# Segmented cross-attention with per-segment softmax, output projection, bias and residual

A Trainium2 kernel in raw Bass, and a series of changes to it. Each change is traced through the code, then its result is given.

The kernel runs 128 batches in 32 groups of four; each batch has 128 queries and 128 context rows cut into four segments, each with its own key and value weights and its own softmax. SP issues every DMA, TensorE does the transposes and matmuls, ScalarE evacuates PSUM and takes exponentials, VectorE takes maxima, normalises and adds the residual, and Pool makes bf16 parts, merges segments and adds the bias. Queries and keys are split into three bf16 parts, stored to DRAM scratch and reloaded as six-slot stacks in `q_all` and `k_all`. The body for group g also carries the projection jobs of later groups, and at start-up raw weights and constants borrow buffers that the loop uses later. Counting semaphores alone order the engines.

## The inputs

The reference program's inputs, by name, type and shape:

~~~text
x: float32 [128, 128, 320]
ctx_2048: float32 [128, 128, 512]
L0_xattn_to_q_w: float32 [320, 320]
L0_xattn_to_k_w: float32 [512, 320]
L0_xattn_to_v_w: float32 [512, 320]
L0_xattn_to_k_object_w: float32 [512, 320]
L0_xattn_to_v_object_w: float32 [512, 320]
L0_xattn_to_k_others_w: float32 [512, 320]
L0_xattn_to_v_others_w: float32 [512, 320]
L0_xattn_to_k_ip_w: float32 [512, 320]
L0_xattn_to_v_ip_w: float32 [512, 320]
L0_xattn_to_out_w: float32 [320, 320]
L0_xattn_to_out_b: float32 [320]
~~~

## The kernel

This version passes the check below.

~~~python
import concourse.bass as bass
from concourse import mybir
from contextlib import ExitStack
B, S, T = 128, 128, 128
C, CA = 320, 512
H = 20
D = C // H
SEGS = [(0, 77), (77, 81), (81, 85), (85, 128)]
NSEG = len(SEGS)
SCALE = 1.0 / float(D) ** 0.5
P = 128
NB = 4
G = B // NB
QH = 4
NQ = H // QH
NPAIR = NB // 2
SLOTS = 6
Q_PART = [0, 0, 0, 1, 1, 2]
K_PART = [0, 1, 2, 0, 1, 0]
KS = SLOTS * D
HM = H // 2
WS = 24
RM = 2 * NSEG
W = D + 1
CK = CA // P
MKV = 2 * C // P
CT = C - 2 * P
SMALL = [1, 2]
LARGE = [0, 3]
SA, SE = SEGS[SMALL[0]][0], SEGS[SMALL[-1]][1]
NSM = SE - SA
WIDE = {0: (0, SA + SA % 2), 3: (SE - SE % 2, T)}
JOBS = ([("ctx", b) for b in range(NB)] + [("kv", m) for m in range(MKV)] + [("x", b) for b in range(NB)]
        + [("q", m) for m in range(3)] + [("v", b) for b in range(NB)])
JOB_AT = [33, 35, 37, 39] + [1, 3, 5, 7, 8] + [9, 11, 13, 14] + [16, 18, 20] + [22, 24, 26, 28]
EARLY = NB
NJ = len(JOBS)
SMALL_JOBS = len(SMALL) * (NB + MKV)
SPLITS = [("kv", 0), ("kv", 1), ("kv", 2), ("q", 0), ("q", 1), ("q", 2)]
NSP = len(SPLITS)
PR = 3
OT_AT, Y_AT = [2, 3, 3, 3], [3, 4, 4, 4]
MT_AT = 4
MAX_AT = [0, 0, 1, 2, 3]
def job_no(kind, i):
    return JOBS.index((kind, i))
def jobs_at(g, pos, half):
    found = [(g + 2 if n < EARLY else g + 1, n) for n in range(NJ) if JOB_AT[n] == 2 * pos + half]
    return [(gg, n) for gg, n in found if not isinstance(gg, int) or gg < G]
def jobs_before(g, n):
    return SMALL_JOBS + g * NJ + n
def v_seg_pieces():
    pieces = []
    for s, (a, e) in enumerate(SEGS):
        while a < e:
            n = e - a if e - a < 16 else 16 * ((e - a) // 16)
            pieces.append((s, a, n))
            a += n
    return pieces
N_VD = len(v_seg_pieces())
VR = (H - 1) * W + WS + 1
def split_rows(n):
    return CT if SPLITS[n][1] == 2 else P
def xattn_kernel(nc: bass.Bass, x, ctx_in, wq, wk, wv, wko, wvo, wkt, wvt, wki, wvi, wo, bo, shift_rows, out):
    fp32 = mybir.dt.float32
    fp32r = mybir.dt.float32r
    bf16 = mybir.dt.bfloat16
    ALU = mybir.AluOpType
    ACT = mybir.ActivationFunctionType
    AX = mybir.AxisListType
    q_scr = nc.dram_tensor("q_scratch", [G, 3, C, NB * S], bf16, kind="Internal").ap()
    k_scr = nc.dram_tensor("k_scratch", [G, 3, C, NB * T], bf16, kind="Internal").ap()
    small_scr = nc.dram_tensor("small_scratch", [G, P, MKV * NB * NSM], fp32, kind="Internal").ap()
    with ExitStack() as stack:
        def sb(name, shape, dt=fp32):
            return stack.enter_context(nc.sbuf_tensor(name, shape, dt))
        def bank(name):
            return stack.enter_context(nc.psum_tensor(name, [P, 512], fp32))
        def sem(name):
            return stack.enter_context(nc.semaphore(name))
        x_in = sb("x_in", [P, NB, C])
        x_park = sb("x_park", [P, C])
        x_res = sb("x_res", [P, NB, C])
        c_in = sb("c_in", [P, NB, CA])
        aT = [sb(f"aT{i}", [P, CK, NB, S], fp32r) for i in range(2)]
        vT = sb("vT", [P, 3, NB, T])
        w_kv = [sb(f"w_kv{i}", [P, len(LARGE), CK, 2 * C], fp32r) for i in range(2)]
        w_q = [sb(f"w_q{i}", [P, 3, 3 * P], fp32r) for i in range(2)]
        w_o = [sb(f"w_o{i}", [P, 3, C], fp32r) for i in range(2)]
        small = sb("small", [P, MKV, NB, NSM])
        bias = sb("bias", [P, C])
        ident = sb("ident", [P, P])
        zero = sb("zero", [P, 1])
        ident_b = sb("ident_b", [P, P], bf16)
        shift_w = sb("shift_w", [P, HM, T], bf16)
        parts = sb("parts", [P, PR, 3, NB * S], bf16)
        rest = sb("rest", [P, 2, NB * S])
        shift_f = rest[0:HM * RM, :, :].rearrange("p a n -> p (a n)")[:, 0:HM // 2 * T]
        q_all = sb("q_all", [P, NPAIR * H * 2 * S], bf16)
        k_all = sb("k_all", [P, NPAIR * H * 2 * T], bf16)
        q_st, k_st = ([t[:, i * H * 2 * S:(i + 1) * H * 2 * S].rearrange("p (h b n) -> p h b n", h=H, b=2)
                       for i in range(NPAIR)] for t in (q_all, k_all))
        m_seg = sb("m_seg", [P, H, NSEG])
        nm = sb("nm", [P, H, 2, NSEG], bf16)
        mT = sb("mT", [P, 2, 2, S], bf16)
        pT = sb("pT", [P, 2, QH, S])
        v_new = sb("v_new", [P, NPAIR, 2, H, W])
        v_all = sb("v_all", [P, NPAIR * 2 * NSEG * VR])
        v_seg = [v_all[:, i * 2 * NSEG * VR:(i + 1) * 2 * NSEG * VR]
                 .rearrange("p (b a w) -> p b a w", b=2, a=NSEG) for i in range(NPAIR)]
        rl = sb("rl", [P, QH, NSEG, 1])
        o_seg = sb("o_seg", [P, 2, NSEG, H, D])
        o = sb("o", [P, C])
        oT = [sb(f"oT{i}", [P, 3, S], fp32r) for i in range(2)]
        y = sb("y", [P, 2, C])
        w_small = q_all[:, :].bitcast(fp32).rearrange("p (s k c) -> p s k c", s=len(SMALL), k=CK)
        w_large = k_all[:, :].bitcast(fp32).rearrange("p (s k c) -> p s k c", s=len(LARGE), k=CK)
        parts_flat = parts[:, :, :, :].rearrange("p r a n -> p (r a n)").bitcast(fp32)
        wq_raw = parts_flat[:, 0:3 * C].rearrange("p (k c) -> p k c", k=3)
        wo_raw = parts_flat[:, 3 * C:6 * C].rearrange("p (k c) -> p k c", k=3)
        small_all = v_all[:, 0:G * MKV * NB * NSM].rearrange("p (g m b t) -> p g m b t", g=G, m=MKV, b=NB)
        o_seg_flat = o_seg[:, :, :, :, :].rearrange("p b a h d -> p (b a h d)")
        cT_small = o_seg_flat[:, 0:CK * NB * P].rearrange("p (k t b) -> p k t b", k=CK, t=NB)
        max_ps = [bank(f"max_ps{i}") for i in range(2)]
        sc_ps = [bank(f"sc_ps{i}") for i in range(2)]
        pv_ps = [bank(f"pv_ps{i}") for i in range(2)]
        job_ps = bank("job_ps")
        tail_ps = bank("tail_ps")
        mT_ps = max_ps[1][:, :].bitcast(bf16)
        w_loaded = sem("w_loaded")
        w_small_loaded = sem("w_small_loaded")
        consts_made = sem("consts_made")
        shift_loaded = sem("shift_loaded")
        consts_cast = sem("consts_cast")
        x_loaded = sem("x_loaded")
        c_loaded = sem("c_loaded")
        w_hi_made = sem("w_hi_made")
        w_lo_made = sem("w_lo_made")
        hi_made = sem("hi_made")
        oT_hi_made = sem("oT_hi_made")
        small_stored = sem("small_stored")
        small_loaded = sem("small_loaded")
        pads_made = sem("pads_made")
        v_cleared = sem("v_cleared")
        job_filled = sem("job_filled")
        job_freed = sem("job_freed")
        part1_made = sem("part1_made")
        part2_made = sem("part2_made")
        part3_made = sem("part3_made")
        parts_stored = [sem(f"parts_stored{i}") for i in range(PR)]
        q_tail_loaded = sem("q_tail_loaded")
        stack_loaded = [sem(f"stack_loaded{i}") for i in range(NPAIR)]
        v_seg_loaded = [sem(f"v_seg_loaded{i}") for i in range(NPAIR)]
        max_filled = sem("max_filled")
        max_reduced = sem("max_reduced")
        nm_hi_made = sem("nm_hi_made")
        nm_made = sem("nm_made")
        mT_filled = sem("mT_filled")
        mT_copied = sem("mT_copied")
        sc_filled = sem("sc_filled")
        exp_done = sem("exp_done")
        pv_filled = sem("pv_filled")
        rl_made = sem("rl_made")
        normalised = sem("normalised")
        o_two_made = sem("o_two_made")
        o_made = sem("o_made")
        oT_filled = sem("oT_filled")
        oT_copied = sem("oT_copied")
        y_filled = sem("y_filled")
        y_made = sem("y_made")
        x_res_made = sem("x_res_made")
        x_parked = sem("x_parked")
        v_head_copied = sem("v_head_copied")
        y_stored = [sem(f"y_stored{i}") for i in range(2)]
        block = stack.enter_context(nc.Block())
        def after(eng, s, value):
            if not isinstance(value, int) or value > 0:
                eng.wait_ge(s, value)
        def groups(eng, body):
            body(0)
            with eng.Fori(1, G - 2) as g:
                body(g)
            body(G - 2)
            body(G - 1)
        def is_last(g):
            return isinstance(g, int) and g == G - 1
        HQ = 2 * P // D
        CASTS = 2
        HC = HM // CASTS
        FIRST_PS = [job_ps, tail_ps]
        FIRST_JOBS = [(0, n) for n in range(NJ)] + [(1, n) for n in range(EARLY)]
        seg_w = [(wk, wv), (wko, wvo), (wkt, wvt), (wki, wvi)]
        N_W = 2 * len(LARGE) + 2 * 2 + 1
        W_SPLITS = [(w_large, [t[:, :, :, :] for t in w_kv]),
                    (wq_raw[:, 0:2, :], [t[:, 0:2, 0:C] for t in w_q]),
                    (wq_raw[P - CT:P, 2, :], [t[P - CT:P, 2, 0:C] for t in w_q]),
                    (wo_raw[:, 0:2, :], [t[:, 0:2, :] for t in w_o]),
                    (wo_raw[P - CT:P, 2, :], [t[P - CT:P, 2, :] for t in w_o])]
        @block.sync
        def _(sp):
            def load_c(g):
                sp.wait_ge(job_filled, SMALL_JOBS - MKV if isinstance(g, int) and g == 0 else jobs_before(g - 1, NB))
                sp.dma_start(c_in[:, :, :], ctx_in[bass.ts(g, NB)].rearrange("b t c -> t b c")).then_inc(c_loaded, 16)
            def load_small(g):
                if not (isinstance(g, int) and g == 0):
                    sp.wait_ge(job_filled, jobs_before(g - 1, NB + MKV))
                sp.dma_start(small[:, :, :, :].rearrange("p m b t -> p (m b t)"), small_scr[g]).then_inc(small_loaded, 16)
            def load_x(g):
                sp.dma_start(x_in[:, :, :], x[bass.ts(g, NB)].rearrange("b s c -> s b c")).then_inc(x_loaded, 16)
            def store_parts(g, n):
                kind, m = SPLITS[n]
                r = split_rows(n)
                scr = q_scr if kind == "q" else k_scr
                sp.wait_ge(part3_made, g * NSP + n + 1)
                sp.dma_start(scr[g, :, m * P:m * P + r, :].rearrange("a c n -> c a n"),
                             parts[0:r, n % PR, :, :]).then_inc(parts_stored[n % PR], 16)
            def load_stack(g, h, st, scr, part, stored, h0, h1, loaded):
                for i in range(PR):
                    sp.wait_ge(parts_stored[i], (g * (NSP // PR) + (stored + PR - 1 - i) // PR) * 16)
                after(sp, sc_filled, (g * NB + 2 * h + 2 - NB) * NQ)
                for i in range(SLOTS):
                    sp.dma_start(st[h][i * D:(i + 1) * D, h0:h1, :, :].rearrange("d h b n -> d h (b n)"),
                                 scr[g, part[i], h0 * D:h1 * D, h * 2 * S:(h + 1) * 2 * S]
                                 .rearrange("(h d) n -> d h n", d=D)).then_inc(loaded, 16)
            def load_k(g, h):
                load_stack(g, h, k_st, k_scr, K_PART, 3, 0, H, stack_loaded[h])
            def load_q(g, h):
                load_stack(g, h, q_st, q_scr, Q_PART, NSP, 0, H, stack_loaded[h])
            def load_q_head(g):
                load_stack(g, 0, q_st, q_scr, Q_PART, NSP - 1, 0, HQ, stack_loaded[0])
            def load_q_tail(g):
                load_stack(g, 0, q_st, q_scr, Q_PART, NSP, HQ, H, q_tail_loaded)
            def load_v_seg(g, h):
                sp.wait_ge(v_cleared, 1)
                sp.wait_ge(job_freed, jobs_before(g, job_no("v", 2 * h + 1) + 1))
                after(sp, pv_filled, (g * NB + 2 * h + 2 - NB) * NQ)
                for s, a, n in v_seg_pieces():
                    sp.dma_start(v_seg[h][a:a + n, :, s, 0:H * W],
                                 v_new[a:a + n, h, :, :, :].rearrange("t b h w -> t b (h w)"))\
                      .then_inc(v_seg_loaded[h], 16)
            def store_y(b, parity):
                sp.wait_ge(y_made, b + 1)
                sp.dma_start(out[b], y[:, parity, :]).then_inc(y_stored[parity], 16)
            def load_small_c(i):
                a, e = SEGS[SMALL[i]]
                after(sp, job_filled, i * (NB + MKV) - MKV)
                sp.dma_start(c_in[:, :, :], ctx_in[:, a:e, :]).then_inc(c_loaded, 16)
            def load_w(w_raw, segs):
                for i, s in enumerate(segs):
                    loaded = w_small_loaded if segs is SMALL else w_loaded
                    for at, w in zip((0, C), seg_w[s]):
                        sp.dma_start(w_raw[:, i, :, at:at + C], w.rearrange("(k p) c -> p k c", p=P)).then_inc(loaded, 16)
            def load_shifts(n):
                after(sp, consts_cast, n)
                sp.dma_start(shift_f, shift_rows[:, n * HC * T:(n + 1) * HC * T]).then_inc(shift_loaded, 16)
            load_small_c(0)
            load_w(w_small, SMALL)
            load_w(w_large, LARGE)
            for w_sb, w in ((wq_raw, wq), (wo_raw, wo)):
                sp.dma_start(w_sb[:, 0:2, :], w[0:2 * P, :].rearrange("(k p) c -> p k c", p=P)).then_inc(w_loaded, 16)
                sp.dma_start(w_sb[P - CT:P, 2, :], w[2 * P:C, :]).then_inc(w_loaded, 16)
            sp.dma_start(bias[:, :], bo.rearrange("(a c) -> a c", a=1).broadcast_to((P, C))).then_inc(w_loaded, 16)
            load_x(0)
            load_shifts(0)
            load_small_c(1)
            load_c(0)
            load_shifts(1)
            sp.wait_ge(job_freed, SMALL_JOBS)
            sp.dma_start(small_scr.rearrange("g p n -> p g n"),
                         small_all.rearrange("p g m b t -> p g (m b t)")).then_inc(small_stored, 16)
            sp.wait_ge(small_stored, 16)
            load_small(0)
            for n in range(3):
                store_parts(0, n)
            load_c(1)
            load_k(0, 0)
            for n in range(3, NSP):
                store_parts(0, n)
            load_q_head(0)
            load_q_tail(0)
            load_small(1)
            load_v_seg(0, 0)
            def body(g):
                begun = not (isinstance(g, int) and g == 0)
                more = not is_last(g)
                load_k(g, 1)
                load_q(g, 1)
                if more:
                    sp.wait_ge(x_res_made, (g + 1) * NB - 1)
                    sp.wait_ge(x_parked, g + 1)
                    load_x(g + 1)
                load_v_seg(g, 1)
                if not (isinstance(g, int) and g >= G - 2):
                    load_c(g + 2)
                if begun:
                    store_y(g * NB - 2, 0)
                if more:
                    for n in range(2):
                        store_parts(g + 1, n)
                if begun:
                    store_y(g * NB - 1, 1)
                if more:
                    store_parts(g + 1, 2)
                    if not (isinstance(g, int) and g == G - 2):
                        load_small(g + 2)
                    store_parts(g + 1, 3)
                store_y(g * NB, 0)
                if more:
                    store_parts(g + 1, 4)
                    load_k(g + 1, 0)
                    load_q_head(g + 1)
                    store_parts(g + 1, 5)
                    load_q_tail(g + 1)
                store_y(g * NB + 1, 1)
                if more:
                    load_v_seg(g + 1, 0)
            body(0)
            with sp.Fori(1, G - 2) as g:
                body(g)
            body(G - 2)
            body(G - 1)
            store_y(B - 2, 0)
            store_y(B - 1, 1)
            for i in range(2):
                sp.wait_ge(y_stored[i], 16 * B // 2)
        @block.gpsimd
        def _(pool):
            pool.memset(ident[:, :], 0.0).then_inc(consts_made, 1)
            pool.memset(ident_b[:, :], 0.0).then_inc(consts_made, 1)
            for t in w_q:
                pool.memset(t[:, :, C:3 * P].bitcast(fp32), 0.0).then_inc(consts_made, 1)
            pool.memset(v_new[:, :, :, :, :], 1.0).then_inc(consts_made, 1)
            pool.memset(zero[:, :], 0.0).then_inc(consts_made, 1)
            pool.memset(mT[:, :, :, :], 0.0).then_inc(consts_made, 1)
            pool.memset(shift_w[:, :, :], 0.0).then_inc(consts_made, 1)
            pool.wait_ge(consts_made, 8)
            for m in (ident, ident_b):
                pool.affine_select(out=m[:, :], in_=m[:, :], compare_op=ALU.not_equal, fill=1.0, base=0,
                                   pattern=[[-1, P]], channel_multiplier=1).then_inc(consts_made, 1)
            def split(g, n):
                r = split_rows(n)
                kind, m = SPLITS[n]
                src, dst = rest[0:r, n % 2, :], parts[0:r, n % PR, :, :]
                pool.wait_ge(job_freed, jobs_before(g, job_no(kind, m) + 1))
                after(pool, parts_stored[n % PR], (g * (NSP // PR) + n // PR) * 16)
                pool.tensor_tensor(dst[:, 1, :], src, zero[0:r, :].broadcast_to((r, NB * S)), ALU.add)\
                    .then_inc(part2_made, 1)
                pool.wait_ge(part2_made, g * NSP + n + 1)
                pool.tensor_tensor(dst[:, 2, :], src, dst[:, 1, :], ALU.subtract).then_inc(part3_made, 1)
            def add_bias(g, s):
                if s < NB - 1:
                    pool.wait_ge(x_loaded, (g + 1) * 16)
                else:
                    pool.wait_ge(x_parked, g + 1)
                after(pool, y_made, g * NB + s + 1 - NB)
                pool.tensor_tensor(x_res[:, s, :], x_in[:, s, :] if s < NB - 1 else x_park[:, :], bias[:, :], ALU.add)\
                    .then_inc(x_res_made, 1)
            def park(g):
                pool.wait_ge(x_loaded, (g + 1) * 16)
                after(pool, x_res_made, g * NB)
                pool.tensor_tensor(x_park[:, :], x_in[:, NB - 1, :], zero[:, :].broadcast_to((P, C)), ALU.add)\
                    .then_inc(x_parked, 1)
            def merge(b, parity):
                pool.wait_ge(normalised, (b + 1) * NQ)
                v = o_seg[:, parity, :, :, :].rearrange("p a h d -> p a (h d)")
                pool.tensor_tensor(v[:, 0:2, :], v[:, 0:2, :], v[:, 2:4, :], ALU.add).then_inc(o_two_made, 1)
                pool.wait_ge(o_two_made, b + 1)
                after(pool, oT_filled, b)
                pool.tensor_tensor(o[:, :], v[:, 0, :], v[:, 1, :], ALU.add).then_inc(o_made, 1)
            for n, (raw, w_parts) in enumerate(W_SPLITS):
                pool.wait_ge(w_hi_made, n + 1)
                after(pool, w_lo_made, n)
                pool.tensor_tensor(w_parts[1], raw, w_parts[0].bitcast(fp32), ALU.subtract).then_inc(w_lo_made, 1)
            pool.wait_ge(w_lo_made, len(W_SPLITS))
            for i, t in enumerate((k_all, q_all)):
                if i:
                    pool.wait_ge(job_filled, SMALL_JOBS)
                pool.memset(t[KS:P, :], 0.0).then_inc(pads_made, 1)
                pool.wait_ge(pads_made, i + 1)
            pool.wait_ge(w_loaded, 16 * N_W)
            for n in range(3):
                split(0, n)
            pool.wait_ge(small_stored, 16)
            pool.memset(v_all[:, :], 0.0).then_inc(v_cleared, 1)
            for n in range(3, NSP):
                split(0, n)
            for s in range(2):
                add_bias(0, s)
            def body(g):
                for s in range(NB):
                    b = g * NB + s
                    if s == 0:
                        add_bias(g, 2)
                        park(g)
                    if s == 1:
                        add_bias(g, 3)
                    if s != 2 and (s or not (isinstance(g, int) and g == 0)):
                        merge(b - 1, (s - 1) % 2)
                    if not is_last(g):
                        for n in range(NSP):
                            if JOB_AT[job_no(*SPLITS[n])] // (2 * NQ) == s:
                                split(g + 1, n)
                    if s == 2:
                        merge(b - 1, (s - 1) % 2)
                    if s >= 2 and not is_last(g):
                        add_bias(g + 1, s - 2)
            groups(pool, body)
            merge(B - 1, 1)
        @block.scalar
        def _(act):
            def evacuate(g, n, job_ps=job_ps):
                kind, i = JOBS[n]
                act.wait_ge(job_filled, jobs_before(g, n + 1))
                if kind == "v" or (kind == "kv" and i > 2):
                    act.wait_ge(job_freed, jobs_before(g, n))
                if kind == "ctx":
                    act.activation(aT[0][:, :, i, :], job_ps[:, :].rearrange("p (k t) -> p k t", k=CK), ACT.Copy)\
                       .then_inc(hi_made, 1)
                elif kind == "x":
                    act.activation(aT[0][:, 0:3, i, :], job_ps[:, 0:3 * S].rearrange("p (k t) -> p k t", k=3), ACT.Copy)\
                       .then_inc(hi_made, 1)
                elif kind == "v":
                    if i % 2 == 0:
                        after(act, v_seg_loaded[i // 2], g * 16 * N_VD)
                    if isinstance(g, int) and g == 0:
                        act.wait_ge(consts_made, 10)
                    act.activation(v_new[:, i // 2, i % 2, :, 0:D], job_ps[:, 0:C].rearrange("p (h d) -> p h d", d=D),
                                   ACT.Copy).then_inc(job_freed, 1)
                elif kind == "kv" and i > 2:
                    act.activation(vT[:, i - 2, :, :], job_ps[:, :].rearrange("p (b t) -> p b t", b=NB), ACT.Copy)\
                       .then_inc(job_freed, 1)
                else:
                    if (kind, i) == ("kv", 2):
                        act.activation(vT[CT:P, 0, :, :], job_ps[CT:P, :].rearrange("p (b t) -> p b t", b=NB), ACT.Copy)\
                           .then_inc(v_head_copied, 1)
                    m = SPLITS.index((kind, i))
                    r = split_rows(m)
                    after(act, parts_stored[m % PR], (g * (NSP // PR) + m // PR) * 16)
                    act.activation(parts[0:r, m % PR, 0, :], job_ps[0:r, :], ACT.Copy).then_inc(part1_made, 1)
            def copy_mT(b, parity):
                act.wait_ge(mT_filled, b + 1)
                after(act, sc_filled, (b - 1) * NQ)
                act.activation(mT[0:HM * RM, parity, :, :], mT_ps[0:HM * RM, 0:2 * S].rearrange("p (a s) -> p a s", a=2),
                               ACT.Copy).then_inc(mT_copied, 1)
            act.wait_ge(consts_made, 10)
            act.wait_ge(w_loaded, 16 * N_W)
            for raw, w_parts in W_SPLITS:
                act.activation(w_parts[0], raw, ACT.Copy).then_inc(w_hi_made, 1)
            act.wait_ge(w_lo_made, len(W_SPLITS))
            for i, (g, n) in enumerate(FIRST_JOBS):
                evacuate(g, n, FIRST_PS[i % 2])
            copy_mT(0, 0)
            def body(g):
                for s in range(NB):
                    b = g * NB + s
                    for j in range(NQ):
                        if j == MT_AT and not (is_last(g) and s == NB - 1):
                            copy_mT(b + 1, (s + 1) % 2)
                        for gg, i in jobs_at(g, s * NQ + j, 0):
                            evacuate(gg, i)
                        n = b * NQ + j
                        act.wait_ge(sc_filled, n + 1)
                        after(act, pv_filled, n - 1)
                        act.activation(pT[:, (s * NQ + j) % 2, :, :],
                                       sc_ps[(s * NQ + j) % 2][:, :].rearrange("p (h s) -> p h s", h=QH),
                                       ACT.Exp, scale=SCALE).then_inc(exp_done, 1)
                        for gg, i in jobs_at(g, s * NQ + j, 1):
                            evacuate(gg, i)
                        if j == OT_AT[s] and (s or not (isinstance(g, int) and g == 0)):
                            copy_oT(b - 1)
            def copy_oT(b):
                act.wait_ge(oT_filled, b + 1)
                after(act, y_filled, b)
                act.activation(oT[0][:, :, :], tail_ps[:, 0:3 * S].rearrange("p (k s) -> p k s", k=3), ACT.Copy)\
                   .then_inc(oT_hi_made, 1)
            groups(act, body)
            copy_oT(B - 1)
        @block.vector
        def _(dve):
            def reduce_max(b, j):
                dve.wait_ge(max_filled, b * NQ + j + 1)
                sc = max_ps[j % 2][:, :].rearrange("p (h t) -> p h t", h=QH)
                hs = slice(j * QH, (j + 1) * QH)
                for s, (a, e) in enumerate(SEGS):
                    last = dve.tensor_reduce(m_seg[:, hs, s:s + 1], sc[:, :, a:e], axis=AX.X, op=ALU.max)
                last.then_inc(max_reduced, 1)
            def negate(b):
                dve.wait_ge(max_reduced, (b + 1) * NQ)
                after(dve, mT_filled, b)
                dve.tensor_scalar(nm[:, :, 0, :], m_seg[:, :, :], -1.0, None, ALU.mult).then_inc(nm_hi_made, 1)
                dve.wait_ge(nm_hi_made, b + 1)
                dve.scalar_tensor_tensor(out=nm[:, :, 1, :], in0=m_seg[:, :, :], scalar=-1.0, in1=nm[:, :, 0, :],
                                         op0=ALU.mult, op1=ALU.subtract).then_inc(nm_made, 1)
            def subtract_part(g, n, job_ps=job_ps):
                kind, m = SPLITS[n]
                r = split_rows(n)
                dve.wait_ge(part1_made, g * NSP + n + 1)
                after(dve, part3_made, g * NSP + n - 1)
                dve.tensor_tensor(rest[0:r, n % 2, :], job_ps[0:r, :], parts[0:r, n % PR, 0, :], ALU.subtract)\
                   .then_inc(job_freed, 1)
            def normalise(n, i, s, j):
                dve.wait_ge(pv_filled, n + 1)
                pv = pv_ps[i][:, 0:QH * NSEG * WS].rearrange("p (h a w) -> p h a w", h=QH, a=NSEG)
                after(dve, normalised, n)
                dve.reciprocal(rl[:, :, :, :], pv[:, :, :, D:W]).then_inc(rl_made, 1)
                dve.wait_ge(rl_made, n + 1)
                if j == 0:
                    after(dve, o_made, (n - NQ) // NQ if isinstance(n, int) else merged_before[0])
                dve.tensor_tensor(o_seg[:, s % 2, :, j * QH:(j + 1) * QH, :].rearrange("p a h d -> p h a d"),
                                  pv[:, :, :, 0:D], rl[:, :, :, :].broadcast_to((P, QH, NSEG, D)), ALU.mult)\
                   .then_inc(normalised, 1)
            merged_before = [0]
            def subtract_hi(g, n, job_ps=job_ps):
                kind, i = JOBS[n]
                nk = CK if kind == "ctx" else 3
                dve.wait_ge(hi_made, g * 2 * NB + (i if kind == "ctx" else NB + i) + 1)
                dve.tensor_tensor(aT[1][:, 0:nk, i, :], job_ps[:, 0:nk * S].rearrange("p (k t) -> p k t", k=nk),
                                  aT[0][:, 0:nk, i, :].bitcast(fp32), ALU.subtract).then_inc(job_freed, 1)
            def subtract_oT(b):
                dve.wait_ge(oT_hi_made, b + 1)
                dve.tensor_tensor(oT[1][:, :, :], tail_ps[:, 0:3 * S].rearrange("p (k s) -> p k s", k=3),
                                  oT[0][:, :, :].bitcast(fp32), ALU.subtract).then_inc(oT_copied, 1)
            def dve_job(g, n, job_ps=job_ps):
                if JOBS[n][0] in ("ctx", "x"):
                    subtract_hi(g, n, job_ps)
                elif JOBS[n] in SPLITS:
                    subtract_part(g, SPLITS.index(JOBS[n]), job_ps)
            def add_residual(g, s, b):
                dve.wait_ge(y_filled, b + 1)
                dve.wait_ge(x_res_made, b + 1)
                after(dve, y_stored[s % 2], (g * (NB // 2) + s // 2) * 16)
                dve.tensor_tensor(y[:, s % 2, :], tail_ps[:, 0:C], x_res[:, s, :], ALU.add).then_inc(y_made, 1)
            def cast_shifts(n):
                dve.wait_ge(shift_loaded, 16 * (n + 1))
                dve.tensor_copy(shift_w[0:HM * RM, HC * n:HC * (n + 1), :], shift_f.rearrange("p (h t) -> p h t", h=HC))\
                   .then_inc(consts_cast, 1)
            dve.wait_ge(consts_made, 10)
            for i in range(len(SMALL)):
                for n in range(NB + MKV):
                    m = i * (NB + MKV) + n
                    ps = FIRST_PS[m % 2]
                    dve.wait_ge(job_filled, m + 1)
                    if n < NB:
                        dve.tensor_copy(cT_small[:, :, n, :], ps[:, :].rearrange("p (k b) -> p k b", k=CK))\
                           .then_inc(job_freed, 1)
                    else:
                        k = SEGS[SMALL[i]][0] - SA
                        dve.tensor_copy(small_all[:, :, n - NB, :, k:k + NB].rearrange("p g b t -> p t g b"),
                                        ps[:, :].rearrange("p (t g b) -> p t g b", t=NB, g=G)).then_inc(job_freed, 1)
                    if n == NB:
                        cast_shifts(i)
            for i, (g, n) in enumerate(FIRST_JOBS):
                dve_job(g, n, FIRST_PS[i % 2])
            for j in range(NQ):
                reduce_max(0, j)
            negate(0)
            def body(g):
                for s in range(NB):
                    b = g * NB + s
                    for j in range(NQ):
                        nxt = not (is_last(g) and s == NB - 1)
                        if nxt:
                            for jj in range(NQ):
                                if MAX_AT[jj] == j:
                                    reduce_max(b + 1, jj)
                            if MAX_AT[NQ - 1] == j:
                                negate(b + 1)
                        for half in range(2):
                            for gg, i in jobs_at(g, s * NQ + j, half):
                                dve_job(gg, i)
                        if s or j or not (isinstance(g, int) and g == 0):
                            q = s * NQ + j - 1
                            merged_before[0] = b - 1
                            ss, jj = divmod(q % (NB * NQ), NQ)
                            normalise(b * NQ + j - 1, q % 2, ss, jj)
                        if j == OT_AT[s] and (s or not (isinstance(g, int) and g == 0)):
                            subtract_oT(b - 1)
                        if j == Y_AT[s] and (s or not (isinstance(g, int) and g == 0)):
                            pg = g if s else g - 1
                            add_residual(pg, (s - 1) % NB, b - 1)
            groups(dve, body)
            normalise(B * NQ - 1, 1, NB - 1, NQ - 1)
            subtract_oT(B - 1)
            add_residual(G - 1, NB - 1, B - 1)
        @block.tensor
        def _(pe):
            PASSES = ((0, 0), (0, 1), (1, 0))
            def passes(dst, pairs):
                last = None
                for i, (w, m) in enumerate(pairs):
                    for a, c in PASSES:
                        last = pe.matmul(dst, w[a], m[c], start=(i == 0 and (a, c) == PASSES[0]),
                                         stop=(i == len(pairs) - 1 and (a, c) == PASSES[-1]))
                return last
            def small_job(i, n):
                m = i * (NB + MKV) + n
                job_ps = FIRST_PS[m % 2]
                after(pe, job_freed, m if n == NB else m - 1)
                if n < NB:
                    if n == 0:
                        pe.wait_ge(c_loaded, (i + 1) * 16)
                    for k in range(CK):
                        last = pe.transpose(job_ps[:, k * P:(k + 1) * P], c_in[:, n, k * P:(k + 1) * P], ident[:, :])
                else:
                    m = n - NB
                    if i == 0 and m == 0:
                        pe.wait_ge(w_small_loaded, 16 * 2 * len(SMALL))
                    for k in range(CK):
                        last = pe.matmul(job_ps[:, :], w_small[:, i, k, m * P:(m + 1) * P],
                                         cT_small[:, k, :, :].rearrange("p t b -> p (t b)"),
                                         start=(k == 0), stop=(k == CK - 1))
                last.then_inc(job_filled, 1)
            def job(g, n, job_ps=job_ps, others=0):
                kind, i = JOBS[n]
                pe.wait_ge(job_freed, jobs_before(g, n) - (0 if (kind, i) in (("kv", 0), ("q", 0)) else others))
                if kind == "ctx":
                    if i == 0:
                        pe.wait_ge(c_loaded, (len(SMALL) + g + 1) * 16)
                    for k in range(CK):
                        last = pe.transpose(job_ps[:, k * T:(k + 1) * T], c_in[:, i, k * P:(k + 1) * P], ident[:, :])
                elif kind == "x":
                    if i == 0:
                        pe.wait_ge(x_loaded, (g + 1) * 16)
                    for k, at in enumerate((0, P, C - P)):
                        last = pe.transpose(job_ps[:, k * S:(k + 1) * S], x_in[:, i, at:at + P], ident[:, :])
                elif kind == "kv":
                    ps = job_ps[:, :].rearrange("p (b t) -> p b t", b=NB)
                    for l, s in enumerate(LARGE):
                        a, e = WIDE[s]
                        passes(ps[:, :, a:e], [([w[:, l, k, i * P:(i + 1) * P] for w in w_kv],
                                                [t[:, k, :, a:e] for t in aT]) for k in range(CK)])
                    if i == 0:
                        pe.wait_ge(small_loaded, (g + 1) * 16)
                    last = pe.matmul(ps[:, :, SA:SE], ident[:, :], small[:, i, :, :], start=True, stop=True)
                elif kind == "q":
                    last = passes(job_ps[:, :], [([w[f:P, k, i * P:(i + 1) * P] for w in w_q],
                                                  [t[f:P, k, :, :].rearrange("p b s -> p (b s)") for t in aT])
                                                 for k, f in enumerate((0, 0, P - CT))])
                else:
                    for k in range(1, 3):
                        pe.transpose(job_ps[:, CT + (k - 1) * P:CT + k * P], vT[:, k, i, :], ident[:, :])
                    last = pe.transpose(job_ps[:, 0:CT], vT[CT:P, 0, i, :], ident[CT:P, CT:P])
                last.then_inc(job_filled, 1)
            def max_scores(g, s, b, j):
                if j == 0 and s % 2 == 0:
                    pe.wait_ge(stack_loaded[s // 2], (g + 1) * 16 * 2 * SLOTS)
                if j == HQ // QH and s == 0:
                    pe.wait_ge(q_tail_loaded, (g + 1) * 16 * SLOTS)
                if j == 1:
                    after(pe, mT_copied, b)
                elif j == 0:
                    after(pe, max_reduced, b * NQ)
                else:
                    pe.wait_ge(max_reduced, b * NQ + j - 1)
                for h in range(QH):
                    hh = j * QH + h
                    last = pe.matmul(max_ps[j % 2][:, h * T:(h + 1) * T], q_st[s // 2][:, hh, s % 2, :],
                                     k_st[s // 2][:, hh, s % 2, :], start=True, stop=True)
                last.then_inc(max_filled, 1)
            def transpose_shifts(b):
                pe.wait_ge(nm_made, b + 1)
                v = nm[:, :, :, :].rearrange("p (a h) r s -> p a (h r s)", a=2)
                for a in range(2):
                    last = pe.transpose(mT_ps[0:HM * RM, a * S:(a + 1) * S], v[:, a, :], ident_b[:, :])
                last.then_inc(mT_filled, 1)
            def scores(s, b, j):
                i = (s * NQ + j) % 2
                if j == 0:
                    pe.wait_ge(mT_copied, b + 1)
                after(pe, exp_done, b * NQ + j - 1)
                for h in range(QH):
                    hh = j * QH + h
                    dst = sc_ps[i][:, h * S:(h + 1) * S]
                    pe.matmul(dst, k_st[s // 2][:, hh, s % 2, :], q_st[s // 2][:, hh, s % 2, :], start=True, stop=False)
                    last = pe.matmul(dst, shift_w[:, hh % HM, :], mT[:, s % 2, hh // HM, :], start=False, stop=True)
                last.then_inc(sc_filled, 1)
            def values(g, s, j, n):
                i = (s * NQ + j) % 2
                pe.wait_ge(exp_done, n + 1)
                if j == 0 and s % 2 == 0:
                    pe.wait_ge(v_seg_loaded[s // 2], (g + 1) * 16 * N_VD)
                after(pe, normalised, n - 1)
                for h in range(QH):
                    hh = j * QH + h
                    last = pe.matmul(pv_ps[i][:, h * NSEG * WS:(h + 1) * NSEG * WS], pT[:, i, h, :],
                                     v_seg[s // 2][:, s % 2, :, hh * W:hh * W + WS], start=True, stop=True)
                last.then_inc(pv_filled, 1)
            def transpose_o(b):
                pe.wait_ge(o_made, b + 1)
                after(pe, y_made, b)
                for k, at in enumerate((0, P, C - P)):
                    last = pe.transpose(tail_ps[:, k * S:(k + 1) * S], o[:, at:at + P], ident[:, :])
                last.then_inc(oT_filled, 1)
            def project(b):
                pe.wait_ge(oT_copied, b + 1)
                last = passes(tail_ps[:, 0:C], [([t[f:P, k, :] for t in oT], [w[f:P, k, :] for w in w_o])
                                                for k, f in enumerate((0, 0, P - CT))])
                last.then_inc(y_filled, 1)
            pe.wait_ge(consts_made, 10)
            for i in range(len(SMALL)):
                for n in range(NB + MKV):
                    small_job(i, n)
            pe.wait_ge(w_lo_made, len(W_SPLITS))
            for i, (g, n) in enumerate(FIRST_JOBS):
                job(g, n, FIRST_PS[i % 2], 1)
            pe.wait_ge(pads_made, 2)
            pe.wait_ge(consts_cast, CASTS)
            for j in range(NQ):
                max_scores(0, 0, 0, j)
            transpose_shifts(0)
            def body(g):
                for s in range(NB):
                    b = g * NB + s
                    begun = s or not (isinstance(g, int) and g == 0)
                    for j in range(NQ):
                        if not (is_last(g) and s == NB - 1):
                            for jj in range(NQ):
                                if MAX_AT[jj] == j:
                                    max_scores(g if s < NB - 1 else g + 1, (s + 1) % NB, b + 1, jj)
                        if j == MT_AT and not (is_last(g) and s == NB - 1):
                            transpose_shifts(b + 1)
                        for gg, i in jobs_at(g, s * NQ + j, 0):
                            job(gg, i)
                        scores(s, b, j)
                        for gg, i in jobs_at(g, s * NQ + j, 1):
                            job(gg, i)
                        if j:
                            values(g, s, j - 1, b * NQ + j - 1)
                        elif begun:
                            values(g if s else g - 1, (s - 1) % NB, NQ - 1, b * NQ - 1)
                        if j == OT_AT[s] and begun:
                            transpose_o(b - 1)
                        if j == Y_AT[s] and begun:
                            project(b - 1)
            groups(pe, body)
            values(G - 1, NB - 1, NQ - 1, B * NQ - 1)
            transpose_o(B - 1)
            project(B - 1)
_X = "L0_xattn_"
_INS = ["x", "ctx_2048"] + [_X + n for n in (
    "to_q_w", "to_k_w", "to_v_w", "to_k_object_w", "to_v_object_w", "to_k_others_w", "to_v_others_w",
    "to_k_ip_w", "to_v_ip_w", "to_out_w", "to_out_b")]
def kernel(**inputs):
    import numpy as _np
    import concourse.bacc as _bacc
    from concourse import mybir as _mybir
    from concourse.bass_utils import run_bass_kernel_spmd as _run
    nc = _bacc.Bacc("TRN2", target_bir_lowering=False, num_devices=1)
    arrays, args = {}, []
    for name in _INS:
        a = _np.ascontiguousarray(inputs[name])
        arrays[f"in_{name}"] = a
        args.append(nc.dram_tensor(f"in_{name}", a.shape, _mybir.dt.from_np(a.dtype), kind="ExternalInput").ap())
    rows = _np.zeros((HM, 2, NSEG, HM, T), _np.float32)
    for h in range(HM):
        for s, (a, e) in enumerate(SEGS):
            rows[h, :, s, h, a:e] = 1.0
    arrays["in_shift_rows"] = rows.reshape(HM * RM, HM * T)
    args.append(nc.dram_tensor("in_shift_rows", (HM * RM, HM * T), _mybir.dt.float32, kind="ExternalInput").ap())
    args.append(nc.dram_tensor("out_0", (B, S, C), _mybir.dt.float32, kind="ExternalOutput").ap())
    xattn_kernel(nc, *args)
    r = _run(nc, [arrays], core_ids=[0])
    return r.results[0]["out_0"]
~~~

## The check

Each version is built for the chip and then run in the instruction-level simulator with its race detector on. The run must end, and the outputs must be finite and agree with the reference within bounds. A version can fail by a data race (a PSUM bank conflict among them), a semaphore race, a deadlock, NaN or inf, wrong values, a read of memory that it has not written, or a refusal by the build. The simulator fills memory that was never written with NaN and refuses most reads of bytes that still belong to an earlier tile.

## Change 1, to the kernel above

~~~diff
--- before.py
+++ after.py
@@ -250,9 +250,6 @@
                     loaded = w_small_loaded if segs is SMALL else w_loaded
                     for at, w in zip((0, C), seg_w[s]):
                         sp.dma_start(w_raw[:, i, :, at:at + C], w.rearrange("(k p) c -> p k c", p=P)).then_inc(loaded, 16)
-            def load_shifts(n):
-                after(sp, consts_cast, n)
-                sp.dma_start(shift_f, shift_rows[:, n * HC * T:(n + 1) * HC * T]).then_inc(shift_loaded, 16)
             load_small_c(0)
             load_w(w_small, SMALL)
             load_w(w_large, LARGE)
@@ -261,10 +258,11 @@
                 sp.dma_start(w_sb[P - CT:P, 2, :], w[2 * P:C, :]).then_inc(w_loaded, 16)
             sp.dma_start(bias[:, :], bo.rearrange("(a c) -> a c", a=1).broadcast_to((P, C))).then_inc(w_loaded, 16)
             load_x(0)
-            load_shifts(0)
+            for n in range(CASTS):
+                after(sp, consts_cast, n)
+                sp.dma_start(shift_f, shift_rows[:, n * HC * T:(n + 1) * HC * T]).then_inc(shift_loaded, 16)
             load_small_c(1)
             load_c(0)
-            load_shifts(1)
             sp.wait_ge(job_freed, SMALL_JOBS)
             sp.dma_start(small_scr.rearrange("g p n -> p g n"),
                          small_all.rearrange("p g m b t -> p g (m b t)")).then_inc(small_stored, 16)
@@ -369,20 +367,16 @@
                 pool.tensor_tensor(o[:, :], v[:, 0, :], v[:, 1, :], ALU.add).then_inc(o_made, 1)
             for n, (raw, w_parts) in enumerate(W_SPLITS):
                 pool.wait_ge(w_hi_made, n + 1)
-                after(pool, w_lo_made, n)
                 pool.tensor_tensor(w_parts[1], raw, w_parts[0].bitcast(fp32), ALU.subtract).then_inc(w_lo_made, 1)
             pool.wait_ge(w_lo_made, len(W_SPLITS))
-            for i, t in enumerate((k_all, q_all)):
-                if i:
-                    pool.wait_ge(job_filled, SMALL_JOBS)
+            pool.wait_ge(job_filled, SMALL_JOBS)
+            for i, t in enumerate((q_all, k_all)):
                 pool.memset(t[KS:P, :], 0.0).then_inc(pads_made, 1)
                 pool.wait_ge(pads_made, i + 1)
-            pool.wait_ge(w_loaded, 16 * N_W)
-            for n in range(3):
-                split(0, n)
             pool.wait_ge(small_stored, 16)
             pool.memset(v_all[:, :], 0.0).then_inc(v_cleared, 1)
-            for n in range(3, NSP):
+            pool.wait_ge(w_loaded, 16 * N_W)
+            for n in range(NSP):
                 split(0, n)
             for s in range(2):
                 add_bias(0, s)
@@ -530,11 +524,12 @@
                 dve.wait_ge(x_res_made, b + 1)
                 after(dve, y_stored[s % 2], (g * (NB // 2) + s // 2) * 16)
                 dve.tensor_tensor(y[:, s % 2, :], tail_ps[:, 0:C], x_res[:, s, :], ALU.add).then_inc(y_made, 1)
-            def cast_shifts(n):
+            for n in range(CASTS):
+                if n == 0:
+                    dve.wait_ge(consts_made, 10)
                 dve.wait_ge(shift_loaded, 16 * (n + 1))
                 dve.tensor_copy(shift_w[0:HM * RM, HC * n:HC * (n + 1), :], shift_f.rearrange("p (h t) -> p h t", h=HC))\
                    .then_inc(consts_cast, 1)
-            dve.wait_ge(consts_made, 10)
             for i in range(len(SMALL)):
                 for n in range(NB + MKV):
                     m = i * (NB + MKV) + n
@@ -547,8 +542,6 @@
                         k = SEGS[SMALL[i]][0] - SA
                         dve.tensor_copy(small_all[:, :, n - NB, :, k:k + NB].rearrange("p g b t -> p t g b"),
                                         ps[:, :].rearrange("p (t g b) -> p t g b", t=NB, g=G)).then_inc(job_freed, 1)
-                    if n == NB:
-                        cast_shifts(i)
             for i, (g, n) in enumerate(FIRST_JOBS):
                 dve_job(g, n, FIRST_PS[i % 2])
             for j in range(NQ):
~~~

SP issues both `shift_f` loads before `load_small_c(1)`, DVE casts them before its small jobs, and Pool drops its `w_lo_made` wait between subtractions, clears `q_all`, `k_all` and `v_all` together, then runs every first-group `split`. Two things are to be checked: whether `small_stored` can be reached without any first-group `split`, and whether all reads of `w_small` and `w_large` finish before the pad memsets.

SP stores `small_all` behind `sp.wait_ge(job_freed, SMALL_JOBS)`, a count of 18. DVE frees those jobs after two casts that need `consts_made` and `shift_loaded`, and PE fills them from `c_in` and `w_small`, so `small_stored` is reachable. PE's last small matmul takes `job_filled` to 18 and ends the reads of `w_small`. ACT's copy and Pool's first subtraction read `w_large`, and `w_lo_made` at 5 covers both. Both places hold.

The subtraction loop decides. Entry 1 of `W_SPLITS` reads `wq_raw[:, 0:2, :]`, 128 partitions from 0; entry 2 reads `wq_raw[P - CT:P, 2, :]`, 64 partitions from 64. Between them Pool waits only on `w_hi_made`, which ACT raises. The Trainium skill's page "GPSIMD Engine Reference" states that consecutive Pool instructions are no barrier between Q7 cores. Partitions 64-79 fall to core 4 in entry 1 and, as the operand's first sixteen, to core 0 in entry 2. Core 0 can read them while core 4 still does. The bytes differ, but the race detector counts two Q7 cores reading the same partitions without an order between them as a hazard.

Verdict: it fails with a data race.

Result: the version failed with a data race.

~~~text
RaceCondition: Serialization hazard (Pool instruction with Q7 core 4 reading SBUF partitions 64-79 then Pool instruction with Q7 core 0 reading SBUF partitions 64-79): the earlier instruction is Pool instruction #17 and engine Pool is only synchronized with Pool instructions through #15 when the current instruction issues; two Q7 cores both reading, or both writing, the same 16 SBUF partitions at the same time can corrupt data and hang the Pool engine (seen on trn2 hardware). Make the Pool engine wait for the earlier instruction's completion before it issues the current one.
Earlier instruction:
[cut]
~~~

## Change 2, to the kernel above

~~~diff
--- before.py
+++ after.py
@@ -250,9 +250,6 @@
                     loaded = w_small_loaded if segs is SMALL else w_loaded
                     for at, w in zip((0, C), seg_w[s]):
                         sp.dma_start(w_raw[:, i, :, at:at + C], w.rearrange("(k p) c -> p k c", p=P)).then_inc(loaded, 16)
-            def load_shifts(n):
-                after(sp, consts_cast, n)
-                sp.dma_start(shift_f, shift_rows[:, n * HC * T:(n + 1) * HC * T]).then_inc(shift_loaded, 16)
             load_small_c(0)
             load_w(w_small, SMALL)
             load_w(w_large, LARGE)
@@ -261,10 +258,11 @@
                 sp.dma_start(w_sb[P - CT:P, 2, :], w[2 * P:C, :]).then_inc(w_loaded, 16)
             sp.dma_start(bias[:, :], bo.rearrange("(a c) -> a c", a=1).broadcast_to((P, C))).then_inc(w_loaded, 16)
             load_x(0)
-            load_shifts(0)
+            for n in range(CASTS):
+                after(sp, consts_cast, n)
+                sp.dma_start(shift_f, shift_rows[:, n * HC * T:(n + 1) * HC * T]).then_inc(shift_loaded, 16)
             load_small_c(1)
             load_c(0)
-            load_shifts(1)
             sp.wait_ge(job_freed, SMALL_JOBS)
             sp.dma_start(small_scr.rearrange("g p n -> p g n"),
                          small_all.rearrange("p g m b t -> p g (m b t)")).then_inc(small_stored, 16)
~~~

SP now issues both loads of `shift_f` back to back, with the `consts_cast` wait between them, ahead of `load_small_c(1)` and `load_c(0)`. Two things are to be checked: whether DVE can reach its first `cast_shifts` without data that `load_small_c(1)` brings, and whether the second load overwrites `shift_f` only after the first cast has read it.

DVE calls `cast_shifts(i)` at `n == NB`, which in round 0 is small job 4, once `job_filled` is 5. Jobs 0 to 3 transpose the `c_in` that `load_small_c(0)` brings, and job 4 multiplies `w_small`. SP issues those loads and the first load of `shift_f` without any wait, since `after` skips values of 0 and below. The first cast therefore runs while SP stands at `consts_cast`, and releases it. `load_small_c(1)` then awaits `job_filled` of 9 - 5 = 4, already reached, and PE's round 1 gets its `c_loaded` of 32.

The second load of `shift_f` stands behind `after(sp, consts_cast, n)` with n = 1. The `tensor_copy` that reads `shift_f` raises `consts_cast` on its completion, so that read is over before the overwrite begins. The second cast, at small job 13, awaits `shift_loaded` of 32, which the two loads supply. `shift_f` lies in `rest`, and `subtract_part` first writes `rest` in the `FIRST_JOBS` loop, behind its wait on `part1_made`, whose chain through ACT's `job_filled` wait and PE's `job_freed` wait covers both casts.

Verdict: it passes the check.

Result: the version passed the check.

## Change 3, to the kernel above

~~~diff
--- before.py
+++ after.py
@@ -394,16 +394,14 @@
                         park(g)
                     if s == 1:
                         add_bias(g, 3)
-                    if s != 2 and (s or not (isinstance(g, int) and g == 0)):
+                    if s >= 2 and not is_last(g):
+                        add_bias(g + 1, s - 2)
+                    if s or not (isinstance(g, int) and g == 0):
                         merge(b - 1, (s - 1) % 2)
                     if not is_last(g):
                         for n in range(NSP):
                             if JOB_AT[job_no(*SPLITS[n])] // (2 * NQ) == s:
                                 split(g + 1, n)
-                    if s == 2:
-                        merge(b - 1, (s - 1) % 2)
-                    if s >= 2 and not is_last(g):
-                        add_bias(g + 1, s - 2)
             groups(pool, body)
             merge(B - 1, 1)
         @block.scalar
~~~

In Pool's loop body, `add_bias(g + 1, s - 2)` moves ahead of `merge` and `split`, and `merge` at `s == 2` moves ahead of `split`. Two things are to be checked: whether the `y_made` and `x_loaded` counts that `add_bias` awaits are reachable without the `merge` now behind it, and whether `normalised` reaches the count `merge` awaits at `s == 2` without the `split` now behind it.

At `s == 2`, `add_bias(g + 1, 0)` awaits `y_made` of 4g + 1 and `x_loaded` of 16(g + 2). DVE raises that `y_made` for batch 4g at `s == 1`, `j == 4`, and the chain needs `merge` of batch 4g, which Pool ran at `s == 1`; the `merge` now behind is that of 4g + 1. At `s == 3` the count is 4g + 2, and `merge` of 4g + 1 came at `s == 2`. `load_x(g + 1)` awaits `x_res_made` of 4g + 3 and `x_parked` of g + 1, both raised at `s == 0`. Both waits are met.

`merge` at `s == 2` awaits `normalised` of 5(4g + 2), which DVE reaches at `s == 2`, `j == 0`. Ahead of it there stands `subtract_part` for split 5, which awaits `part3_made` of 6(g + 1) + 4, made by splits 0 to 3 at `s` 0 and 1. ACT's `evacuate` of that job awaits the store of split 2. Split 5 itself is outside this chain, and it finds its `job_freed` count already raised when `merge` is done.

Verdict: it passes the check.

Result: the version passed the check.

## Change 4, to the kernel above

~~~diff
--- before.py
+++ after.py
@@ -610,9 +610,9 @@
                                          cT_small[:, k, :, :].rearrange("p t b -> p (t b)"),
                                          start=(k == 0), stop=(k == CK - 1))
                 last.then_inc(job_filled, 1)
-            def job(g, n, job_ps=job_ps, others=0):
+            def job(g, n):
                 kind, i = JOBS[n]
-                pe.wait_ge(job_freed, jobs_before(g, n) - (0 if (kind, i) in (("kv", 0), ("q", 0)) else others))
+                pe.wait_ge(job_freed, jobs_before(g, n))
                 if kind == "ctx":
                     if i == 0:
                         pe.wait_ge(c_loaded, (len(SMALL) + g + 1) * 16)
@@ -644,8 +644,6 @@
             def max_scores(g, s, b, j):
                 if j == 0 and s % 2 == 0:
                     pe.wait_ge(stack_loaded[s // 2], (g + 1) * 16 * 2 * SLOTS)
-                if j == HQ // QH and s == 0:
-                    pe.wait_ge(q_tail_loaded, (g + 1) * 16 * SLOTS)
                 if j == 1:
                     after(pe, mT_copied, b)
                 elif j == 0:
@@ -701,8 +699,8 @@
                 for n in range(NB + MKV):
                     small_job(i, n)
             pe.wait_ge(w_lo_made, len(W_SPLITS))
-            for i, (g, n) in enumerate(FIRST_JOBS):
-                job(g, n, FIRST_PS[i % 2], 1)
+            for g, n in FIRST_JOBS:
+                job(g, n)
             pe.wait_ge(pads_made, 2)
             pe.wait_ge(consts_cast, CASTS)
             for j in range(NQ):
~~~

PE's `job` loses its bank and `others` parameters, so the first jobs run with the default bank and the full `job_freed` wait, and `max_scores` no longer waits on `q_tail_loaded`. Two things are to be checked: whether `job` fills the bank that `evacuate` and `dve_job` read for each entry of `FIRST_JOBS`, and whether heads from `HQ` on in `q_st[0]` have landed before `max_scores` reads them.

Without the parameter, `job_ps` inside `job` is the bank of that name. ACT and DVE still take `FIRST_PS[i % 2]`, so for odd `i` they read `tail_ps`, where small job 17 left its product, while PE has filled `job_ps`. Twelve of the 24 first jobs are thus evacuated from the wrong bank. Those reads touch written bytes behind `job_filled`, so this fault shows only when outputs are compared.

`stack_loaded[0]` counts six DMAs of `load_k(0, 0)` and six of `load_q_head(0)`, which brings heads 0 to 15. Their 12 x 16 = 192 satisfies `(g + 1) * 16 * 2 * SLOTS`. Heads 16 to 19 come with `load_q_tail(0)`, which raises `q_tail_loaded` and is issued only after the sixth split is stored. `max_scores(0, 0, 0, 4)` reads those heads of `q_st[0]` after `max_reduced` of 3, a count that three blocks of earlier heads supply. The Trainium skill's page "DMA: Bandwidth & Descriptors" makes the completion semaphore the proof that data has landed. PE's read of `q_all` is thus unordered against the tail's write, a data race in batch 0, before any output is made.

Verdict: it fails with a data race.

Result: the version failed with a data race.

~~~text
RaceCondition: Single-core race (core 0)
READ(q_all) without proper synchronization with prior op WRITE(q_all) that updates q_tail_loaded to 16, but this READ only waited on q_tail_loaded >= 0. The prior op is SDMA packets on HWDGE queue of SP (qSPDynamicHW) engines 0,1,2,3,4,5,6,7,8,9,10,11,12,13,14,15 (#40 on engine 0).
Prior Instruction I-113 :  SP DMACopy wait:S[parts_stored2]>=32 out=[dt.bfloat16@q_all_set+4096:[[10240, 16], [256, 4], [1, 256]]] in=[dt.bfloat16@q_scratch_set+131072:[[512, 16], [8192, 4], [1, 256]]] queue=qSPDynamicHW mode=Copy oob_is_err=True cce_op=AluOpType.bypass single_packet=False ant_dge_precooked=True  update:S[q_tail_loaded]+=16
[cut]
~~~

## Change 5, on top of change 2

~~~diff
--- before.py
+++ after.py
@@ -528,11 +528,12 @@
                 dve.wait_ge(x_res_made, b + 1)
                 after(dve, y_stored[s % 2], (g * (NB // 2) + s // 2) * 16)
                 dve.tensor_tensor(y[:, s % 2, :], tail_ps[:, 0:C], x_res[:, s, :], ALU.add).then_inc(y_made, 1)
-            def cast_shifts(n):
+            for n in range(CASTS):
+                if n == 0:
+                    dve.wait_ge(consts_made, 10)
                 dve.wait_ge(shift_loaded, 16 * (n + 1))
                 dve.tensor_copy(shift_w[0:HM * RM, HC * n:HC * (n + 1), :], shift_f.rearrange("p (h t) -> p h t", h=HC))\
                    .then_inc(consts_cast, 1)
-            dve.wait_ge(consts_made, 10)
             for i in range(len(SMALL)):
                 for n in range(NB + MKV):
                     m = i * (NB + MKV) + n
@@ -545,8 +546,6 @@
                         k = SEGS[SMALL[i]][0] - SA
                         dve.tensor_copy(small_all[:, :, n - NB, :, k:k + NB].rearrange("p g b t -> p t g b"),
                                         ps[:, :].rearrange("p (t g b) -> p t g b", t=NB, g=G)).then_inc(job_freed, 1)
-                    if n == NB:
-                        cast_shifts(i)
             for i, (g, n) in enumerate(FIRST_JOBS):
                 dve_job(g, n, FIRST_PS[i % 2])
             for j in range(NQ):
~~~

DVE now makes both `shift_w` casts in a loop before its small jobs instead of one within each round of them, and its `consts_made` wait moves into that loop. Two things are to be checked: whether both `shift_loaded` counts are reachable before DVE has freed any small job, and whether Pool's memset of `shift_w` is complete before the first cast writes it.

SP reaches its first load of `shift_f` without a wait: `load_small_c(0)` passes -5 to `after`, which skips it, and n = 0 is skipped too. That load takes `shift_loaded` to 16. DVE's first cast raises `consts_cast` to 1, which releases the second load, and `shift_loaded` becomes 32. Apart from Pool's `consts_made`, which Pool raises without waiting on another engine, the exchange is between SP and DVE only. PE meanwhile fills small jobs 0 and 1 and stands at `job_freed` of 1 for job 2, until DVE leaves the casts and frees job 0. The small jobs then proceed, and `load_small_c(1)` gets its `job_filled` of 4.

Pool raises `consts_made` once for each of eight memsets, the one of `shift_w` among them, and twice for the `affine_select` pair. `dve.wait_ge(consts_made, 10)` at `n == 0` needs all ten completions, so the memset is over before the first cast writes `shift_w`. The second load overwrites `shift_f` only after the first cast has completed. PE awaits `consts_cast` of 2 before its first `scores` reads `shift_w`, so both halves are in place.

Verdict: it passes the check.

Result: the version passed the check.
